# First raw-Bass version of a fused graph layer: layer norm, one-hot adjacency build with GNN and batch norms, quadratic attention, and top-2 mixture-of-experts

A Trainium2 kernel in raw Bass, reviewed for correctness before it was run.

## The reference

~~~python
import numpy as np
import jax
import jax.numpy as jnp
def _softmax(x, axis=-1):
    return jax.nn.softmax(x, axis=axis)
def _gelu(x):
    return jax.nn.gelu(x, approximate=True)
def _silu(x):
    return jax.nn.silu(x)
def _sigmoid(x):
    return jax.nn.sigmoid(x)
def _layernorm(x, axis=-1, eps=1e-05):
    m = jnp.mean(x, axis=axis, keepdims=True)
    v = jnp.var(x, axis=axis, keepdims=True)
    return (x - m) / jnp.sqrt(v + eps)
def _scatter_add(tgt, idx, src, axis=0):
    return tgt.at[idx].add(src)
def _segment_sum(src, seg, n):
    return jax.ops.segment_sum(src, seg, n)
kernel_name = 'mk_gps_d1_gnn_r32_cba17b'
def setup_inputs(seed: int=0):
    np.random.seed(seed)
    _w = jnp.asarray
    def _rec_inputs():
        import jax
        import jax.numpy as jnp
        _gk = jax.random.key(seed)
        x = -8.776e-05 + 1 * jax.random.normal(jax.random.fold_in(_gk, 1), (625, 256), jnp.float32)
        _s = jax.random.randint(jax.random.fold_in(_gk, 2), (10000,), 0, 625, jnp.int32)
        _d = jax.random.randint(jax.random.fold_in(_gk, 3), (10000,), 0, 625, jnp.int32)
        _loop = jnp.arange(625, dtype=jnp.int32)
        src = jnp.concatenate([_s, _d, _loop])
        dst = jnp.concatenate([_d, _s, _loop])
        _o = jnp.argsort(dst, stable=True)
        src = src[_o]
        dst = dst[_o]
        edge_weight = jax.random.uniform(jax.random.fold_in(_gk, 12), (20625,), jnp.float32, 0.0, 0.999998)
        return (x, src, dst, edge_weight)
    x, src, dst, edge_weight = _rec_inputs()
    def _L0_gnn_setup():
        import jax, jax.numpy as jnp
        import numpy as np
        N = 625
        E = 10000
        D_IN = 256
        D_OUT = 256
        BN_EPS = 1e-05
        def _batchnorm(h, gamma, beta):
            mean = jnp.mean(h, axis=0)
            var = jnp.var(h, axis=0)
            return (h - mean) * jax.lax.rsqrt(var + BN_EPS) * gamma + beta
        key = jax.random.key(seed)
        ks = jax.random.split(key, 10)
        x = jax.random.normal(ks[0], (N, D_IN), dtype=jnp.float32)
        edge_index = jax.random.randint(ks[1], (2, E), 0, N, dtype=jnp.int64)
        edge_weight = jax.random.uniform(ks[2], (E,), dtype=jnp.float32)
        s1 = 1.0 / np.sqrt(D_IN)
        s2 = 1.0 / np.sqrt(D_OUT)
        W1 = jax.random.uniform(ks[3], (D_IN, D_OUT), minval=-s1, maxval=s1, dtype=jnp.float32)
        b1 = jax.random.uniform(ks[4], (D_OUT,), minval=-s1, maxval=s1, dtype=jnp.float32)
        g1 = jnp.ones((D_OUT,), jnp.float32)
        be1 = jnp.zeros((D_OUT,), jnp.float32)
        W2 = jax.random.uniform(ks[5], (D_OUT, D_OUT), minval=-s2, maxval=s2, dtype=jnp.float32)
        b2 = jax.random.uniform(ks[6], (D_OUT,), minval=-s2, maxval=s2, dtype=jnp.float32)
        g2 = jnp.ones((D_OUT,), jnp.float32)
        be2 = jnp.zeros((D_OUT,), jnp.float32)
        eps = jnp.zeros((1,), jnp.float32)
        return {'x': x, 'edge_index': edge_index, 'edge_weight': edge_weight, 'W1': W1, 'b1': b1, 'g1': g1, 'be1': be1, 'W2': W2, 'b2': b2, 'g2': g2, 'be2': be2, 'eps': eps}
    _L0_gnn_all = _L0_gnn_setup()
    _L0_gnn_in = {k: v for k, v in _L0_gnn_all.items() if k in ('W1', 'b1', 'g1', 'be1', 'W2', 'b2', 'g2', 'be2', 'eps')}
    del _L0_gnn_all
    def _L0_mix_setup():
        import jax, jax.numpy as jnp
        import numpy as np
        A, Bc, Cc = (0.5, 1.0, 1.0)
        H = 8
        EPS = 1e-12
        def _normalize(t):
            n = jnp.linalg.norm(t, axis=-1, keepdims=True)
            return t / jnp.maximum(n, EPS)
        key = jax.random.key(seed)
        ks = jax.random.split(key, 5)
        B, N, C = (8, 64, 256)
        D = C // H
        x = jax.random.normal(ks[0], (B, N, C), dtype=jnp.float32)
        Wqkv = jax.random.normal(ks[1], (3 * H * D, C), dtype=jnp.float32) * 0.02
        bqkv = jnp.zeros((3 * H * D,), dtype=jnp.float32)
        Wproj = jax.random.normal(ks[2], (C, H * D), dtype=jnp.float32) * 0.02
        bproj = jnp.zeros((C,), dtype=jnp.float32)
        temperature = jnp.ones((1, H, 1, 1), dtype=jnp.float32)
        return {'x': x, 'Wqkv': Wqkv, 'bqkv': bqkv, 'Wproj': Wproj, 'bproj': bproj, 'temperature': temperature}
    _L0_mix_all = _L0_mix_setup()
    _L0_mix_in = {k: v for k, v in _L0_mix_all.items() if k in ('Wqkv', 'bqkv', 'Wproj', 'bproj', 'temperature')}
    del _L0_mix_all
    def _L0_ffn_setup():
        import jax, jax.numpy as jnp
        import numpy as np
        B, T, D, H, E = (16, 128, 256, 512, 8)
        key = jax.random.key(seed)
        ks = jax.random.split(key, 5)
        x = jax.random.normal(ks[0], (B, T, D), dtype=jnp.float32)
        gate_w = jax.random.normal(ks[1], (D, E), dtype=jnp.float32) * 0.02
        gate_b = jnp.zeros((E,), dtype=jnp.float32)
        W1 = jax.random.normal(ks[2], (E, D, H), dtype=jnp.float32) * 0.02
        b1 = jnp.zeros((E, H), dtype=jnp.float32)
        W2 = jax.random.normal(ks[3], (E, H, D), dtype=jnp.float32) * 0.02
        b2 = jnp.zeros((E, D), dtype=jnp.float32)
        return {'x': x, 'gate_w': gate_w, 'gate_b': gate_b, 'W1': W1, 'b1': b1, 'W2': W2, 'b2': b2}
    _L0_ffn_all = _L0_ffn_setup()
    _L0_ffn_in = {k: v for k, v in _L0_ffn_all.items() if k in ('gate_w', 'gate_b', 'W1', 'b1', 'W2', 'b2')}
    del _L0_ffn_all
    return {'x': x, 'src': src, 'dst': dst, 'edge_weight': edge_weight, 'L0_gnn_W1': _L0_gnn_in['W1'], 'L0_gnn_b1': _L0_gnn_in['b1'], 'L0_gnn_g1': _L0_gnn_in['g1'], 'L0_gnn_be1': _L0_gnn_in['be1'], 'L0_gnn_W2': _L0_gnn_in['W2'], 'L0_gnn_b2': _L0_gnn_in['b2'], 'L0_gnn_g2': _L0_gnn_in['g2'], 'L0_gnn_be2': _L0_gnn_in['be2'], 'L0_gnn_eps': _L0_gnn_in['eps'], 'L0_mix_Wqkv': _L0_mix_in['Wqkv'], 'L0_mix_bqkv': _L0_mix_in['bqkv'], 'L0_mix_Wproj': _L0_mix_in['Wproj'], 'L0_mix_bproj': _L0_mix_in['bproj'], 'L0_mix_temperature': _L0_mix_in['temperature'], 'L0_ffn_gate_w': _L0_ffn_in['gate_w'], 'L0_ffn_gate_b': _L0_ffn_in['gate_b'], 'L0_ffn_W1': _L0_ffn_in['W1'], 'L0_ffn_b1': _L0_ffn_in['b1'], 'L0_ffn_W2': _L0_ffn_in['W2'], 'L0_ffn_b2': _L0_ffn_in['b2']}
def reference(x, src, dst, edge_weight, L0_gnn_W1, L0_gnn_b1, L0_gnn_g1, L0_gnn_be1, L0_gnn_W2, L0_gnn_b2, L0_gnn_g2, L0_gnn_be2, L0_gnn_eps, L0_mix_Wqkv, L0_mix_bqkv, L0_mix_Wproj, L0_mix_bproj, L0_mix_temperature, L0_ffn_gate_w, L0_ffn_gate_b, L0_ffn_W1, L0_ffn_b1, L0_ffn_W2, L0_ffn_b2):
    import jax
    import jax.numpy as jnp
    def _L0_gnn_ref(x, edge_index, edge_weight, W1, b1, g1, be1, W2, b2, g2, be2, eps):
        import jax, jax.numpy as jnp
        import numpy as np
        N = 625
        E = 10000
        D_IN = 256
        D_OUT = 256
        BN_EPS = 1e-05
        def _batchnorm(h, gamma, beta):
            mean = jnp.mean(h, axis=0)
            var = jnp.var(h, axis=0)
            return (h - mean) * jax.lax.rsqrt(var + BN_EPS) * gamma + beta
        src = edge_index[0]
        dst = edge_index[1]
        msg = edge_weight[:, None] * x[src]
        agg = jax.ops.segment_sum(msg, dst, num_segments=N)
        out = agg + (1.0 + eps[0]) * x
        h = out @ W1 + b1
        h = _batchnorm(h, g1, be1)
        h = h @ W2 + b2
        h = _batchnorm(h, g2, be2)
        return h
    def _L0_mix_ref(x, Wqkv, bqkv, Wproj, bproj, temperature):
        import jax, jax.numpy as jnp
        import numpy as np
        A, Bc, Cc = (0.5, 1.0, 1.0)
        H = 8
        EPS = 1e-12
        def _normalize(t):
            n = jnp.linalg.norm(t, axis=-1, keepdims=True)
            return t / jnp.maximum(n, EPS)
        B, N, C = x.shape
        D = C // H
        scale = float(D) ** 0.25
        qkv = (x @ Wqkv.T + bqkv).reshape(B, N, 3, H, D)
        qkv = jnp.transpose(qkv, (2, 0, 3, 1, 4))
        q, k, v = (qkv[0], qkv[1], qkv[2])
        q = q * scale
        v1 = jnp.concatenate([jnp.ones((B, H, N, 1), dtype=v.dtype), v], axis=-1)
        qn = _normalize(q) * (scale * temperature)
        kn = _normalize(k) * scale
        vN = v1 / N
        kv_mod = jnp.einsum('bhni,bhnj,bhne->bhije', kn, kn, vN)
        kv = jnp.einsum('bhnd,bhne->bhde', kn, vN)
        vsum = jnp.sum(vN, axis=-2)[:, :, None, :]
        y = A * jnp.einsum('bhni,bhnj,bhije->bhne', qn, qn, kv_mod) + scale ** 2 * Bc * jnp.einsum('bhnd,bhde->bhne', qn, kv) + scale ** 4 * Cc * vsum
        y_norm, y = (y[..., :1], y[..., 1:])
        y = y / y_norm
        out = jnp.transpose(y, (0, 2, 1, 3)).reshape(B, N, H * D)
        return out @ Wproj.T + bproj
    def _L0_ffn_ref(x, gate_w, gate_b, W1, b1, W2, b2):
        import jax, jax.numpy as jnp
        import numpy as np
        B, T, D, H, E = (16, 128, 256, 512, 8)
        Bb, Tt, Dd = x.shape
        Ee = gate_w.shape[1]
        xf = x.reshape(-1, Dd)
        N = xf.shape[0]
        logits = xf @ gate_w + gate_b
        probs = jax.nn.softmax(logits, axis=-1)
        top2_vals, top2_idx = jax.lax.top_k(probs, 2)
        cw = jnp.zeros((N, Ee), dtype=xf.dtype).at[jnp.arange(N)[:, None], top2_idx].add(top2_vals)
        def step(acc, params):
            w1, bb1, w2, bb2, we = params
            h = jax.nn.gelu(xf @ w1 + bb1, approximate=False)
            y = h @ w2 + bb2
            return (acc + we[:, None] * y, None)
        out, _ = jax.lax.scan(step, jnp.zeros_like(xf), (W1, b1, W2, b2, cw.T))
        return out.reshape(Bb, Tt, Dd)
    edge_index = jnp.stack([src, dst])
    xn = _layernorm(x, axis=-1)
    x = x + _L0_gnn_ref(xn, edge_index, edge_weight, L0_gnn_W1, L0_gnn_b1, L0_gnn_g1, L0_gnn_be1, L0_gnn_W2, L0_gnn_b2, L0_gnn_g2, L0_gnn_be2, L0_gnn_eps) + _L0_mix_ref(xn[None], L0_mix_Wqkv, L0_mix_bqkv, L0_mix_Wproj, L0_mix_bproj, L0_mix_temperature)[0]
    x = x + _L0_ffn_ref(_layernorm(x, axis=-1)[None], L0_ffn_gate_w, L0_ffn_gate_b, L0_ffn_W1, L0_ffn_b1, L0_ffn_W2, L0_ffn_b2)[0]
    return x
_drawn_inputs = setup_inputs
def setup_inputs(seed=0):
    import zlib
    import numpy as np
    out = dict(_drawn_inputs(seed))
    spreads = {'L0_gnn_g1': (1.0, 0.2),
     'L0_gnn_be1': (0.0, 0.8),
     'L0_gnn_g2': (1.0, 0.2),
     'L0_gnn_be2': (0.0, 0.1),
     'L0_mix_bqkv': (0.0, 0.387),
     'L0_mix_bproj': (0.0, 0.1),
     'L0_mix_temperature': (1.0, 0.6),
     'L0_ffn_gate_b': (0.0, 0.62),
     'L0_ffn_b1': (0.0, 0.8),
     'L0_ffn_b2': (0.0, 0.452)}
    factors = {'L0_gnn_b1': 8.0,
     'L0_gnn_b2': 8.0,
     'L0_mix_Wqkv': 8.0,
     'L0_mix_Wproj': 2.706,
     'L0_ffn_gate_w': 2.803,
     'L0_ffn_W1': 4.149,
     'L0_ffn_W2': 3.916}
    for name, (base, spread) in spreads.items():
        noise = np.random.default_rng([zlib.crc32(name.encode()), seed]).standard_normal(out[name].shape)
        drawn = base * np.exp(spread * noise) if base else spread * noise
        out[name] = jnp.asarray(drawn.astype(out[name].dtype))
    for name, factor in factors.items():
        out[name] = (out[name] * factor).astype(out[name].dtype)
    return out
~~~

## The kernel

A first version; none has passed the check yet.

The kernel computes the whole layer on one core in fp32, with hand-placed semaphores between the five engines. Sorted edges become one-hot tiles whose matmuls accumulate a dense transposed adjacency in windowed PSUM regions, and a flag-guarded branch handles edges outside their window. Attention is rewritten as a shifted square plus a constant, and its units are interleaved with the GNN linears and batch norms. Experts run in a two-slot loop with weight refill, and each expert's output is added under its top-2 gate weight.

~~~python
from contextlib import ExitStack
import concourse.bass as bass
from concourse import mybir
F32 = mybir.dt.float32
BF16 = mybir.dt.bfloat16
I32 = mybir.dt.int32
ALU = mybir.AluOpType
ACT = mybir.ActivationFunctionType
AX = mybir.AxisListType
RMAX = bass.bass_isa.ReduceOp.max
N = 625
C = 256
NT, R = 5, 125
KC = C // 128
HALF = 313
NP = 2 * HALF
E = 20625
H, D = 8, 32
NX, HID = 8, 512
MC = HID // 128
LN_EPS = 1e-5
TILES_REG = 21
REGIONS = 8
TILES = TILES_REG * REGIONS
REAL_TILES = -(-E // 128)
STEP = 81
WIN = 18
BEFORE = 6
KEYS = WIN * NT
SLOTS = 6
TILE_OFF = [(j * 128 * N) // E for j in range(TILES_REG)]
REG_NODES = TILE_OFF[-1] + WIN
REG_COLS = REG_NODES * NT
AW = STEP * (REGIONS - 1) + REG_NODES
COL = {n: i for i, n in enumerate(["gb1", "gb1_", "gg1", "gg1_", "gbe1", "gbe1_",
                                   "gb2", "gb2_", "gg2", "gg2_", "gbe2", "gbe2_"])}
COL_FB1 = 12
COLS = COL_FB1 + NX * MC
ROW_BQKV, ROW_BPROJ, ROW_GB, ROW_TEMP, ROW_EPS = 0, 768, 1024, 1032, 1040
ROWS = 1041
CST_ID, CST_IOTA, CST_KEY = 0, 128, 256
CST_RANK = CST_KEY + TILES
CST_DST = CST_RANK + NX
CSTS = CST_DST + N
SCALE2 = float(D) ** 0.5
SCALE = float(D) ** 0.25
SHIFT = SCALE2
REST = 2.0 * (float(D) - 0.5 * SCALE2 * SCALE2)
def graph_layer(nc, x, esrc, edst, ew, cst, cols, rows, wqkvT, wprojT, gw1, gw2, gatew, fw1, fw2, fb2, out):
    with ExitStack() as ctx:
        def sb(name, shape, dt=F32):
            return ctx.enter_context(nc.sbuf_tensor(name, shape, dt))
        def sem(name):
            return ctx.enter_context(nc.semaphore(name))
        ps = ctx.enter_context(nc.psum_tensor("ps", [128, 8, 512], F32))
        x_sb = sb("x_sb", [R, NT, C])
        cst_sb = sb("cst_sb", [128, CSTS])
        cols_sb = sb("cols_sb", [128, COLS])
        rows_sb = sb("rows_sb", [128, ROWS])
        src_i = sb("src_i", [128, TILES], I32)
        dst_i = sb("dst_i", [128, TILES], I32)
        w_sb = sb("w_sb", [128, TILES])
        wqkv_sb = sb("wqkv_sb", [128, KC, 3 * C])
        wproj_sb = sb("wproj_sb", [128, KC, C])
        gw1_sb = sb("gw1_sb", [128, KC, C])
        gw2_sb = sb("gw2_sb", [128, KC, C])
        gatew_sb = sb("gatew_sb", [128, KC, NX])
        fb2_sb = sb("fb2_sb", [NX, C])
        fw1_sb = sb("fw1_sb", [128, 2, KC, HID])
        fw2_sb = sb("fw2_sb", [128, 2, MC, C])
        ident = cst_sb[:, CST_ID:CST_ID + 128]
        iota = cst_sb[:, CST_IOTA:CST_IOTA + 128]
        stats = sb("stats", [128, NT, 6])
        mv = sb("mv", [128, NT, 2])
        std = sb("std", [128, NT])
        rstd = sb("rstd", [128, NT])
        xn = sb("xn", [R, NT, C])
        xnT = sb("xnT", [128, KC, NP])
        eps_c = sb("eps_c", [128, 1])
        shift_c = sb("shift_c", [128, 1])
        ones = sb("ones", [128, 32])
        rest_c = sb("rest_c", [128, 1])
        zeros = sb("zeros", [128, 512], BF16)
        srcf = sb("srcf", [128, TILES])
        dstf = sb("dstf", [128, TILES])
        chunk = sb("chunk", [128, TILES])
        srow = sb("srow", [128, TILES])
        key = sb("key", [128, TILES])
        out_lo = sb("out_lo", [128, TILES])
        out_win = sb("out_win", [128, TILES])
        w_out = sb("w_out", [128, TILES])
        any_p = sb("any_p", [128, 1])
        any_all = sb("any_all", [128, 1])
        flag = sb("flag", [128, 1], I32)
        oh_src = sb("oh_src", [128, SLOTS, R])
        oh_dst = sb("oh_dst", [128, SLOTS, KEYS])
        A = sb("A", [R, NT, AW])
        full_dst = sb("full_dst", [128, NP])
        full_src = sb("full_src", [128, R])
        in_chunk = sb("in_chunk", [128, TILES])
        qkv = sb("qkv", [R, NT, 3 * C])
        sq = sb("sq", [R, NT, 2 * C])
        ss = sb("ss", [R, NT, 2 * H])
        nrm = sb("nrm", [R, NT, 2 * H])
        qT = sb("qT", [128, KC, NP])
        kT = sb("kT", [128, KC, N])
        temp2 = sb("temp2", [R, H])
        P = sb("P", [R, 2, 4, HALF])
        vrest = sb("vrest", [128, KC])
        rden = sb("rden", [128, HALF])
        yT = sb("yT", [128, KC, NP])
        eps1 = sb("eps1", [128, 1])
        gT = sb("gT", [128, KC, NP])
        hT = sb("hT", [128, KC, NP])
        bst = sb("bst", [128, KC, 2, 6])
        bmv = sb("bmv", [128, KC, 2])
        bstd = sb("bstd", [128, KC])
        bscale = sb("bscale", [128, KC])
        bshift = sb("bshift", [128, KC])
        btmp = sb("btmp", [128, KC])
        uT = sb("uT", [128, KC, NP])
        acc = sb("acc", [R, NT, C])
        x2n = sb("x2n", [R, NT, C])
        x2T = sb("x2T", [128, KC, NP])
        prob = sb("prob", [R, NT, NX])
        red = sb("red", [R, NT])
        rank1 = sb("rank1", [R, NT, NX])
        top1 = sb("top1", [R, NT, NX])
        rest = sb("rest", [R, NT, NX])
        top2 = sb("top2", [R, NT, NX])
        cw = sb("cw", [R, NT, NX])
        cwe = sb("cwe", [R, NX, NT])
        cwT = sb("cwT", [NX, N])
        act_h = sb("act_h", [128, 2, MC, NP])
        cst_in, rows_in, cols_in, edges_in = (sem(n) for n in ("cst_in", "rows_in", "cols_in", "edges_in"))
        x_in = [sem(f"x_in{t}") for t in range(NT)]
        wqkv_in, wsmall_in = sem("wqkv_in"), sem("wsmall_in")
        fw_in = [sem("fw_in0"), sem("fw_in1")]
        out_done = sem("out_done")
        consts_set = sem("consts_set")
        dve_step = sem("dve_step")
        ln_var, ln_std, xn_ready = sem("ln_var"), sem("ln_std"), sem("xn_ready")
        xT_ps, xT_ready = sem("xT_ps"), sem("xT_ready")
        qkv_ps, qkv_ready = sem("qkv_ps"), sem("qkv_ready")
        ss_ready, nrm_ready, qk_normed = sem("ss_ready"), sem("nrm_ready"), sem("qk_normed")
        qkT_ps, qkT_ready = sem("qkT_ps"), sem("qkT_ready")
        vsum_ps, vrest_ready = sem("vsum_ps"), sem("vrest_ready")
        edges_ready, any_ready, flag_max, flag_ready = (sem(n) for n in ("edges_ready", "any_ready", "flag_max", "flag_ready"))
        slot_free, src_ready, dst_ready = sem("slot_free"), sem("src_ready"), sem("dst_ready")
        region_ps, region_added = sem("region_ps"), sem("region_added")
        full_ready, full_used, full_ps, full_added = (sem(n) for n in ("full_ready", "full_used", "full_ps", "full_added"))
        adj_zeroed, adj_ready, chunk_set = sem("adj_zeroed"), sem("adj_ready"), sem("chunk_set")
        scores_ready, squares_ready, pv_done, y_ready = (
            sem(n) for n in ("scores_ready", "squares_ready", "pv_done", "y_ready"))
        agg_ps, agg_ready = sem("agg_ps"), sem("agg_ready")
        lin_ps, lin_ready, bvar_ready, bstd_ready, bn_ready = (
            sem(n) for n in ("lin_ps", "lin_ready", "bvar_ready", "bstd_ready", "bn_ready"))
        mix_ps, mix_added = sem("mix_ps"), sem("mix_added")
        x2n_ready, x2T_ps, x2T_ready = sem("x2n_ready"), sem("x2T_ps"), sem("x2T_ready")
        gate_ps, logits_ready, exp_ready, cw_ready = sem("gate_ps"), sem("logits_ready"), sem("exp_ready"), sem("cw_ready")
        cwT_ps, cwT_ready, bias_ps = sem("cwT_ps"), sem("cwT_ready"), sem("bias_ps")
        up_ps, gelu_ready, down_ps, down_added = sem("up_ps"), sem("gelu_ready"), sem("down_ps"), sem("down_added")
        block = ctx.enter_context(nc.Block())
        UNITS = 4 * NT
        @block.sync
        def _(sp):
            for t in range(NT):
                sp.dma_start(x_sb[:, t, :], x[t * R:(t + 1) * R, :]).then_inc(x_in[t], 16)
            sp.dma_start(src_i[:, :], esrc[:, :]).then_inc(edges_in, 16)
            sp.dma_start(dst_i[:, :], edst[:, :]).then_inc(edges_in, 16)
            sp.dma_start(w_sb[:, :], ew[:, :]).then_inc(edges_in, 16)
            sp.dma_start(wqkv_sb[:, :, :], wqkvT.rearrange("(k p) n -> p k n", p=128)).then_inc(wqkv_in, 16)
            sp.dma_start(cols_sb[:, :], cols[:, :]).then_inc(cols_in, 16)
            for dst, src in ((wproj_sb, wprojT), (gw1_sb, gw1), (gw2_sb, gw2), (gatew_sb, gatew)):
                sp.dma_start(dst[:, :, :], src.rearrange("(k p) n -> p k n", p=128)).then_inc(wsmall_in, 16)
            sp.dma_start(fb2_sb[:, :], fb2[:, :]).then_inc(wsmall_in, 16)
            for s in range(2):
                sp.dma_start(fw1_sb[:, s], fw1[s].rearrange("(k p) n -> p k n", p=128)).then_inc(fw_in[s], 16)
                sp.dma_start(fw2_sb[:, s], fw2[s].rearrange("(k p) n -> p k n", p=128)).then_inc(fw_in[s], 16)
            with sp.Fori(0, NX // 2 - 1) as i:
                for s in range(2):
                    sp.wait_ge(down_ps, (i * 2 + s + 1) * NT)
                    w1 = fw1[bass.ds(i * 2 + 2 + s, 1)].rearrange("e (k p) n -> p (e k) n", p=128)
                    w2 = fw2[bass.ds(i * 2 + 2 + s, 1)].rearrange("e (k p) n -> p (e k) n", p=128)
                    sp.dma_start(fw1_sb[:, s], w1).then_inc(fw_in[s], 16)
                    sp.dma_start(fw2_sb[:, s], w2).then_inc(fw_in[s], 16)
            for t in range(NT):
                sp.wait_ge(down_added, NX * NT + t + 1)
                sp.dma_start(out[t * R:(t + 1) * R, :], acc[:, t, :]).then_inc(out_done, 16)
            sp.wait_ge(out_done, 16 * NT)
        @block.gpsimd
        def _(pool):
            nc.gpsimd.memset(A[:, :, :], 0.0).then_inc(adj_zeroed, 1)
            pool.wait_ge(any_ready, 1)
            nc.gpsimd.partition_all_reduce(any_all[:, :], any_p[:, :], 128, RMAX).then_inc(flag_max, 1)
        @block.scalar
        def _(act):
            act.dma_start(cst_sb[:, :], cst[:, :]).then_inc(cst_in, 16)
            act.dma_start(rows_sb[:, :], rows.partition_broadcast(128)).then_inc(rows_in, 16)
            act.wait_ge(consts_set, 8)
            act.wait_ge(ln_var, 1)
            nc.scalar.activation(std[0:R, :], mv[0:R, :, 1], ACT.Sqrt, bias=eps_c[0:R, :]).then_inc(ln_std, 1)
            for t in range(NT):
                act.wait_ge(xT_ps, t + 1)
                nc.scalar.copy(xnT[:, :, t * R:(t + 1) * R],
                               ps[:, 2 + t % 2, 0:KC * R].rearrange("p (m r) -> p m r", m=KC)).then_inc(xT_ready, 1)
            act.wait_ge(ss_ready, 1)
            nc.scalar.activation(nrm[:, :, 0:H], ss[:, :, 0:H], ACT.Sqrt, scale=SCALE2).then_inc(nrm_ready, 1)
            nc.scalar.activation(nrm[:, :, H:2 * H], ss[:, :, H:2 * H], ACT.Sqrt).then_inc(nrm_ready, 1)
            for t in range(NT):
                act.wait_ge(qkT_ps, t + 1)
                bank = ps[:, 2 + t % 2, 0:4 * R].rearrange("p (a m r) -> p a m r", a=2, m=KC)
                nc.scalar.copy(qT[:, :, t * R:(t + 1) * R], bank[:, 0]).then_inc(qkT_ready, 1)
                nc.scalar.copy(kT[:, :, t * R:(t + 1) * R], bank[:, 1]).then_inc(qkT_ready, 1)
            def square(u):
                for pair in range(2):
                    act.wait_ge(scores_ready, 2 * u + pair + 1)
                    if u >= 2:
                        act.wait_ge(pv_done, u - 1)
                    nc.scalar.activation(P[:, u % 2, 2 * pair:2 * pair + 2, :],
                                         ps[0:R, 4 + 2 * pair:6 + 2 * pair, 0:HALF], ACT.Square,
                                         bias=shift_c[0:R, :]).then_inc(squares_ready, 1)
            def linear_out(layer):
                for m in range(KC):
                    act.wait_ge(lin_ps, layer * KC + m + 1)
                    if layer == 1 and m == 0:
                        act.wait_ge(bn_ready, 1)
                    b = cols_sb[:, (COL["gb1"] if layer == 0 else COL["gb2"]) + m:][:, 0:1]
                    nc.scalar.activation(hT[:, m, :].rearrange("p (a n) -> p a n", a=2), ps[:, 0:2, 0:HALF],
                                         ACT.Identity, bias=b).then_inc(lin_ready, 1)
            def bn_std(layer):
                act.wait_ge(bvar_ready, layer + 1)
                nc.scalar.activation(bstd[:, :], bmv[:, :, 1], ACT.Sqrt, bias=eps_c[:, :]).then_inc(bstd_ready, 1)
            act.wait_ge(cols_in, 16)
            for u in range(UNITS):
                square(u)
                if u == 4:
                    linear_out(0)
                    bn_std(0)
                if u == 9:
                    linear_out(1)
                    bn_std(1)
            act.wait_ge(ln_var, 2)
            nc.scalar.activation(std[0:R, :], mv[0:R, :, 1], ACT.Sqrt, bias=eps_c[0:R, :]).then_inc(ln_std, 1)
            for t in range(NT):
                act.wait_ge(x2T_ps, t + 1)
                nc.scalar.copy(x2T[:, :, t * R:(t + 1) * R],
                               ps[:, t % 2, 0:KC * R].rearrange("p (m r) -> p m r", m=KC)).then_inc(x2T_ready, 1)
            act.wait_ge(logits_ready, 1)
            nc.scalar.activation(prob[:, :, :], prob[:, :, :], ACT.Exp).then_inc(exp_ready, 1)
            with act.Fori(0, NX // 2) as i:
                for s in range(2):
                    for m in range(MC):
                        g = s * MC + m
                        act.wait_ge(up_ps, i * (2 * MC) + g + 1)
                        b = cols_sb[:, bass.ds(i * (2 * MC) + (COL_FB1 + g), 1)]
                        nc.scalar.activation(act_h[:, s, m, :].rearrange("p (a n) -> p a n", a=2),
                                             ps[:, 2 * (m % 2):2 * (m % 2) + 2, 0:HALF],
                                             ACT.Gelu, bias=b).then_inc(gelu_ready, 1)
        @block.vector
        def _(dve):
            steps = [0]
            def then(ins):
                steps[0] += 1
                ins.then_inc(dve_step, 1)
                dve.wait_ge(dve_step, steps[0])
            nc.vector.memset(eps_c[:, :], LN_EPS).then_inc(consts_set, 1)
            nc.vector.memset(zeros[:, :], 0.0).then_inc(consts_set, 1)
            nc.vector.memset(shift_c[:, :], SHIFT).then_inc(consts_set, 1)
            nc.vector.memset(ones[:, :], 1.0).then_inc(consts_set, 1)
            nc.vector.memset(rest_c[:, :], REST).then_inc(consts_set, 1)
            for buf in (xnT, qT, x2T):
                nc.vector.memset(buf[:, :, N:NP], 0.0).then_inc(consts_set, 1)
            dve.wait_ge(consts_set, 8)
            def row_norm(src, dst, ready, layer):
                for t in range(NT):
                    if layer == 0:
                        dve.wait_ge(x_in[t], 16)
                    last = nc.vector.bn_stats(stats[0:R, t, :], src[:, t, :])
                then(last)
                for t in range(NT):
                    last = nc.vector.bn_aggr(mv[0:R, t, :], stats[0:R, t, :])
                last.then_inc(ln_var, 1)
                dve.wait_ge(ln_std, layer + 1)
                then(nc.vector.reciprocal(rstd[0:R, :], std[0:R, :]))
                for t in range(NT):
                    nc.vector.tensor_scalar(dst[:, t, :], src[:, t, :], mv[0:R, t, 0:1], rstd[0:R, t:t + 1],
                                            ALU.subtract, ALU.mult).then_inc(ready, 1)
            row_norm(x_sb, xn, xn_ready, 0)
            dve.wait_ge(edges_in, 48)
            dve.wait_ge(cst_in, 16)
            nc.vector.tensor_copy(srcf[:, :], src_i[:, :])
            then(nc.vector.tensor_copy(dstf[:, :], dst_i[:, :]))
            then(nc.vector.tensor_scalar(chunk[:, :], srcf[:, :], float(R), None, ALU.is_ge))
            for c in range(2, NT):
                then(nc.vector.scalar_tensor_tensor(chunk[:, :], srcf[:, :], float(c * R), chunk[:, :],
                                                    ALU.is_ge, ALU.add))
            nc.vector.scalar_tensor_tensor(srow[:, :], chunk[:, :], -float(R), srcf[:, :], ALU.mult, ALU.add)
            then(nc.vector.scalar_tensor_tensor(key[:, :], dstf[:, :], float(NT), cst_sb[:, CST_KEY:CST_KEY + TILES],
                                                ALU.mult, ALU.add))
            then(nc.vector.tensor_tensor(key[:, :], key[:, :], chunk[:, :], ALU.add))
            nc.vector.tensor_scalar(out_lo[:, :], key[:, :], 0.0, None, ALU.is_lt).then_inc(edges_ready, 1)
            def add_region(i, r):
                dve.wait_ge(region_ps, i * 2 + r + 1)
                dve.wait_ge(region_added, i * 2 + r + 2)
                cols_ = A[:, :, bass.ds(i * (2 * STEP) + r * STEP, REG_NODES)]
                nc.vector.tensor_tensor(cols_, cols_, ps[0:R, r, 0:REG_COLS].rearrange("p (d c) -> p c d", c=NT),
                                        ALU.add).then_inc(region_added, 1)
            dve.wait_ge(adj_zeroed, 1)
            with dve.Fori(0, REGIONS // 2) as i:
                for j in range(2 * TILES_REG):
                    if j == TILES_REG + 2 * SLOTS:
                        add_region(i, 0)
                    t = i * (2 * TILES_REG) + j
                    dve.wait_ge(slot_free, t + 1)
                    nc.vector.tensor_scalar(oh_src[:, j % SLOTS, :], iota[:, 0:R], srow[:, bass.ds(t, 1)], None,
                                            ALU.is_equal).then_inc(src_ready, 1)
                    nc.vector.tensor_scalar(oh_dst[:, j % SLOTS, :], iota[:, 0:KEYS], key[:, bass.ds(t, 1)],
                                            w_sb[:, bass.ds(t, 1)], ALU.is_equal, ALU.mult).then_inc(dst_ready, 1)
                add_region(i, 1)
            then(nc.vector.scalar_tensor_tensor(out_win[:, :], key[:, :], float(KEYS), out_lo[:, :], ALU.is_ge, ALU.add))
            nc.vector.tensor_tensor(w_out[:, :], out_win[:, :], w_sb[:, :], ALU.mult)
            nc.vector.reduce_max(any_p[:, :], out_win[:, 0:REAL_TILES], AX.X).then_inc(any_ready, 1)
            dve.wait_ge(rows_in, 16)
            for t in range(NT):
                dve.wait_ge(qkv_ps, t + 1)
                nc.vector.tensor_tensor(qkv[:, t, 0:512], ps[0:R, 4 + 2 * (t % 2), 0:512],
                                        rows_sb[0:R, ROW_BQKV:ROW_BQKV + 512], ALU.add)
                nc.vector.tensor_tensor(qkv[:, t, 512:768], ps[0:R, 5 + 2 * (t % 2), 0:256],
                                        rows_sb[0:R, ROW_BQKV + 512:ROW_BQKV + 768], ALU.add).then_inc(qkv_ready, 1)
            dve.wait_ge(qkv_ready, NT)
            then(nc.vector.tensor_tensor(sq[:, :, :], qkv[:, :, 0:512], qkv[:, :, 0:512], ALU.mult))
            nc.vector.tensor_reduce(ss[:, :, :], sq[:, :, :].rearrange("p t (h d) -> p t h d", d=D),
                                    AX.X, ALU.add).then_inc(ss_ready, 1)
            nc.vector.tensor_scalar(temp2[:, :], rows_sb[0:R, ROW_TEMP:ROW_TEMP + H], SCALE2, None, ALU.mult)
            dve.wait_ge(nrm_ready, 2)
            then(nc.vector.tensor_scalar(nrm[:, :, :], nrm[:, :, :], 1e-12, None, ALU.max))
            then(nc.vector.reciprocal(nrm[:, :, :], nrm[:, :, :]))
            nc.vector.tensor_tensor(nrm[:, :, 0:H], nrm[:, :, 0:H],
                                    temp2[:, :].unsqueeze(1).to_broadcast([R, NT, H]), ALU.mult)
            then(nc.vector.tensor_scalar(nrm[:, :, H:2 * H], nrm[:, :, H:2 * H], SCALE, None, ALU.mult))
            for t in range(NT):
                nc.vector.tensor_tensor(qkv[:, t, 0:512].rearrange("p (h d) -> p h d", d=D),
                                        qkv[:, t, 0:512].rearrange("p (h d) -> p h d", d=D),
                                        nrm[:, t, :].unsqueeze(2).to_broadcast([R, 2 * H, D]),
                                        ALU.mult).then_inc(qk_normed, 1)
            dve.wait_ge(vsum_ps, 1)
            nc.vector.tensor_copy(vrest[:, :], ps[:, 1, 0:KC]).then_inc(vrest_ready, 1)
            dve.wait_ge(vrest_ready, 1)
            dve.wait_ge(flag_max, 1)
            nc.vector.tensor_copy(flag[:, :], any_all[:, :]).then_inc(flag_ready, 1)
            dve.wait_ge(flag_ready, 1)
            anyf = dve.value_load(flag[0:1, 0:1], min_val=0, max_val=1)
            with dve.If(anyf > 0):
                for c in range(NT):
                    nc.vector.tensor_scalar(in_chunk[:, :], chunk[:, :], float(c), None,
                                            ALU.is_equal).then_inc(chunk_set, 1)
                    dve.wait_ge(chunk_set, 2 * c + 1)
                    nc.vector.tensor_tensor(in_chunk[:, :], in_chunk[:, :], w_out[:, :], ALU.mult).then_inc(chunk_set, 1)
                    dve.wait_ge(chunk_set, 2 * c + 2)
                    with dve.Fori(0, TILES) as t:
                        dve.wait_ge(full_used, t + c * TILES)
                        nc.vector.tensor_scalar(full_dst[:, 0:N], cst_sb[:, CST_DST:CST_DST + N],
                                                dstf[:, bass.ds(t, 1)], None, ALU.is_equal)
                        nc.vector.tensor_scalar(full_src[:, :], iota[:, 0:R], srow[:, bass.ds(t, 1)],
                                                in_chunk[:, bass.ds(t, 1)], ALU.is_equal,
                                                ALU.mult).then_inc(full_ready, 1)
                    dve.wait_ge(full_ps, c + 1)
                    for a, n0, n1 in ((0, 0, HALF), (1, HALF, N)):
                        nc.vector.tensor_tensor(A[:, c, BEFORE + n0:BEFORE + n1], A[:, c, BEFORE + n0:BEFORE + n1],
                                                ps[0:R, a, 0:n1 - n0], ALU.add).then_inc(full_added, 1)
            nc.vector.tensor_scalar(eps1[:, :], rows_sb[:, ROW_EPS:ROW_EPS + 1], 1.0, None, ALU.add).then_inc(adj_ready, 1)
            dve.wait_ge(adj_ready, 1)
            def combine(grp):
                g, half = grp // 2, grp % 2
                dve.wait_ge(pv_done, NT * (grp + 1))
                then(nc.vector.tensor_scalar(rden[:, :], ps[:, 3, 0:HALF], REST * N, None, ALU.add))
                then(nc.vector.reciprocal(rden[:, :], rden[:, :]))
                nc.vector.scalar_tensor_tensor(yT[:, g, half * HALF:(half + 1) * HALF], ps[:, 2, 0:HALF],
                                               vrest[:, g:g + 1], rden[:, :], ALU.add, ALU.mult).then_inc(y_ready, 1)
            def aggregate():
                for m in range(KC):
                    dve.wait_ge(agg_ps, m + 1)
                    nc.vector.scalar_tensor_tensor(gT[:, m, :].rearrange("p (a n) -> p a n", a=2),
                                                   xnT[:, m, :].rearrange("p (a n) -> p a n", a=2), eps1[:, :],
                                                   ps[:, 0:2, 0:HALF], ALU.mult, ALU.add).then_inc(agg_ready, 1)
            def batch_norm(layer, dst, gcol, becol):
                for m in range(KC):
                    dve.wait_ge(lin_ready, layer * KC + m + 1)
                    nc.vector.bn_stats(bst[:, m, 0, :], hT[:, m, 0:HALF])
                    last = nc.vector.bn_stats(bst[:, m, 1, :], hT[:, m, HALF:N])
                then(last)
                for m in range(KC):
                    last = nc.vector.bn_aggr(bmv[:, m, :], bst[:, m, :, :])
                last.then_inc(bvar_ready, 1)
                dve.wait_ge(bstd_ready, layer + 1)
                then(nc.vector.reciprocal(bscale[:, :], bstd[:, :]))
                then(nc.vector.tensor_tensor(bscale[:, :], bscale[:, :], cols_sb[:, gcol:gcol + KC], ALU.mult))
                then(nc.vector.tensor_tensor(btmp[:, :], bmv[:, :, 0], bscale[:, :], ALU.mult))
                then(nc.vector.tensor_tensor(bshift[:, :], cols_sb[:, becol:becol + KC], btmp[:, :], ALU.subtract))
                for m in range(KC):
                    last = nc.vector.tensor_scalar(dst[:, m, :], hT[:, m, :], bscale[:, m:m + 1], bshift[:, m:m + 1],
                                                   ALU.mult, ALU.add)
                last.then_inc(bn_ready, 1)
            dve.wait_ge(cols_in, 16)
            aggregate()
            combine(0)
            batch_norm(0, uT, COL["gg1"], COL["gbe1"])
            combine(1)
            batch_norm(1, gT, COL["gg2"], COL["gbe2"])
            combine(2)
            for t in range(NT):
                last = nc.vector.tensor_tensor(acc[:, t, :], x_sb[:, t, :], rows_sb[0:R, ROW_BPROJ:ROW_BPROJ + C], ALU.add)
            then(last)
            combine(3)
            for t in range(NT):
                dve.wait_ge(mix_ps, t + 1)
                nc.vector.tensor_tensor(acc[:, t, :], acc[:, t, :], ps[0:R, 2 + t % 4, 0:C],
                                        ALU.add).then_inc(mix_added, 1)
            dve.wait_ge(mix_added, NT)
            row_norm(acc, x2n, x2n_ready, 1)
            dve.wait_ge(gate_ps, 1)
            then(nc.vector.tensor_tensor(prob[:, :, :], ps[0:R, 7, 0:NT * NX].rearrange("p (t e) -> p t e", t=NT),
                                         rows_sb[0:R, ROW_GB:ROW_GB + NX].unsqueeze(1).to_broadcast([R, NT, NX]),
                                         ALU.add))
            def per_row(op_out, a, b, op):
                then(nc.vector.tensor_tensor(op_out, a, b[:, :].unsqueeze(2).to_broadcast([R, NT, NX]), op))
            then(nc.vector.tensor_reduce(red[:, :], prob[:, :, :], AX.X, ALU.max))
            nc.vector.tensor_tensor(prob[:, :, :], prob[:, :, :], red[:, :].unsqueeze(2).to_broadcast([R, NT, NX]),
                                    ALU.subtract).then_inc(logits_ready, 1)
            dve.wait_ge(exp_ready, 1)
            then(nc.vector.tensor_reduce(red[:, :], prob[:, :, :], AX.X, ALU.add))
            then(nc.vector.reciprocal(red[:, :], red[:, :]))
            per_row(prob[:, :, :], prob[:, :, :], red, ALU.mult)
            rank = cst_sb[0:R, CST_RANK:CST_RANK + NX].unsqueeze(1).to_broadcast([R, NT, NX])
            def first_max(src, dst):
                then(nc.vector.tensor_reduce(red[:, :], src[:, :, :], AX.X, ALU.max))
                per_row(rank1[:, :, :], src[:, :, :], red, ALU.is_equal)
                then(nc.vector.tensor_tensor(rank1[:, :, :], rank1[:, :, :], rank, ALU.mult))
                then(nc.vector.tensor_reduce(red[:, :], rank1[:, :, :], AX.X, ALU.max))
                per_row(dst[:, :, :], rank1[:, :, :], red, ALU.is_equal)
            first_max(prob, top1)
            then(nc.vector.scalar_tensor_tensor(rest[:, :, :], top1[:, :, :], -2.0, prob[:, :, :], ALU.mult, ALU.add))
            first_max(rest, top2)
            then(nc.vector.tensor_tensor(top1[:, :, :], top1[:, :, :], top2[:, :, :], ALU.add))
            then(nc.vector.tensor_tensor(cw[:, :, :], top1[:, :, :], prob[:, :, :], ALU.mult))
            nc.vector.tensor_copy(cwe[:, :, :], cw[:, :, :].rearrange("p t e -> p e t")).then_inc(cw_ready, 1)
            dve.wait_ge(cwT_ps, 1)
            nc.vector.tensor_copy(cwT[:, 0:4 * R], ps[0:NX, 7, 0:4 * R])
            nc.vector.tensor_copy(cwT[:, 4 * R:N], ps[0:NX, 6, 0:R]).then_inc(cwT_ready, 1)
            for t in range(NT):
                dve.wait_ge(bias_ps, t + 1)
                nc.vector.tensor_tensor(acc[:, t, :], acc[:, t, :],
                                        ps[0:R, 4 + t % 4, 0:C], ALU.add).then_inc(down_added, 1)
            with dve.Fori(0, NX // 2) as i:
                for s in range(2):
                    for t in range(NT):
                        dve.wait_ge(down_ps, i * (2 * NT) + (s * NT + t + 1))
                        wcol = cwe[:, :, :].rearrange("p e t -> p (e t)")[:, bass.ds(i * (2 * NT) + (s * NT + t), 1)]
                        nc.vector.scalar_tensor_tensor(acc[:, t, :], ps[0:R, 4 + t % 4, 0:C],
                                                       wcol, acc[:, t, :], ALU.mult, ALU.add).then_inc(down_added, 1)
        @block.tensor
        def _(pe):
            pe.sem_inc(slot_free, SLOTS)
            pe.sem_inc(region_added, 2)
            pe.sem_inc(gelu_ready, 2)
            pe.wait_ge(cst_in, 16)
            pe.wait_ge(consts_set, 8)
            for t in range(NT):
                pe.wait_ge(xn_ready, t + 1)
                if t >= 2:
                    pe.wait_ge(xT_ready, t - 1)
                for m in range(KC):
                    last = nc.tensor.transpose(ps[:, 2 + t % 2, m * R:(m + 1) * R],
                                               xn[:, t, m * 128:(m + 1) * 128], ident[0:R, 0:R])
                last.then_inc(xT_ps, 1)
            pe.wait_ge(wqkv_in, 16)
            def project(t):
                pe.wait_ge(xT_ready, t + 1)
                if t >= 2:
                    pe.wait_ge(qkv_ready, t - 1)
                for a, n0, n1 in ((0, 0, 512), (1, 512, 768)):
                    for k in range(KC):
                        last = nc.tensor.matmul(ps[0:R, 4 + 2 * (t % 2) + a, 0:n1 - n0],
                                                xnT[:, k, t * R:(t + 1) * R], wqkv_sb[:, k, n0:n1],
                                                start=(k == 0), stop=(k == KC - 1))
                last.then_inc(qkv_ps, 1)
            project(0)
            project(1)
            with pe.Fori(0, REGIONS // 2) as i:
                for r in range(2):
                    pe.wait_ge(region_added, i * 2 + r + 1)
                    nc.tensor.matmul(ps[0:R, r, 0:REG_COLS], zeros[:, 0:R], zeros[:, 0:REG_COLS],
                                     start=True, stop=False, skip_group_check=True)
                    for j in range(TILES_REG):
                        n = r * TILES_REG + j
                        pe.wait_ge(src_ready, i * (2 * TILES_REG) + (n + 1))
                        pe.wait_ge(dst_ready, i * (2 * TILES_REG) + (n + 1))
                        last = nc.tensor.matmul(ps[0:R, r, TILE_OFF[j] * NT:TILE_OFF[j] * NT + KEYS],
                                                oh_src[:, n % SLOTS, :], oh_dst[:, n % SLOTS, :],
                                                start=False, stop=(j == TILES_REG - 1), skip_group_check=True)
                        last.then_inc(slot_free, 1)
                    nc.tensor.matmul(ps[0:R, r, 0:REG_COLS], zeros[:, 0:R], zeros[:, 0:REG_COLS],
                                     start=False, stop=True, skip_group_check=True).then_inc(region_ps, 1)
            for t in range(2, NT):
                project(t)
            for t in range(NT):
                pe.wait_ge(qk_normed, t + 1)
                if t >= 2:
                    pe.wait_ge(qkT_ready, 2 * (t - 1))
                for a in range(2):
                    for m in range(KC):
                        last = nc.tensor.transpose(ps[:, 2 + t % 2, (a * KC + m) * R:(a * KC + m + 1) * R],
                                                   qkv[:, t, a * C + m * 128:a * C + (m + 1) * 128], ident[0:R, 0:R])
                last.then_inc(qkT_ps, 1)
            pe.wait_ge(region_added, REGIONS + 2)
            for g in range(KC):
                for t in range(NT):
                    last = nc.tensor.matmul(ps[:, 1, g:g + 1], qkv[:, t, 512 + g * 128:512 + (g + 1) * 128],
                                            rest_c[0:R, :], start=(t == 0), stop=(t == NT - 1))
            last.then_inc(vsum_ps, 1)
            pe.wait_ge(vrest_ready, 1)
            pe.wait_ge(flag_ready, 1)
            anyf = pe.value_load(flag[0:1, 0:1], min_val=0, max_val=1)
            with pe.If(anyf > 0):
                for c in range(NT):
                    if c:
                        pe.wait_ge(full_added, 2 * c)
                    for a in range(2):
                        nc.tensor.matmul(ps[0:R, a, 0:HALF], zeros[:, 0:R], zeros[:, 0:HALF],
                                         start=True, stop=False, skip_group_check=True)
                    with pe.Fori(0, TILES) as t:
                        pe.wait_ge(full_ready, t + (c * TILES + 1))
                        for a, n0, n1 in ((0, 0, HALF), (1, HALF, N)):
                            last = nc.tensor.matmul(ps[0:R, a, 0:n1 - n0], full_src[:, :], full_dst[:, n0:n1],
                                                    start=False, stop=False, skip_group_check=True)
                        last.then_inc(full_used, 1)
                    for a in range(2):
                        last = nc.tensor.matmul(ps[0:R, a, 0:HALF], zeros[:, 0:R], zeros[:, 0:HALF],
                                                start=False, stop=True, skip_group_check=True)
                    last.then_inc(full_ps, 1)
            def scores(u):
                g, half, kt = u // (2 * NT), (u // NT) % 2, u % NT
                if u == 0:
                    pe.wait_ge(qkT_ready, 2 * NT)
                for j in range(4):
                    if j % 2 == 0 and u >= 1:
                        pe.wait_ge(squares_ready, 2 * (u - 1) + j // 2 + 1)
                    last = nc.tensor.matmul(ps[0:R, 4 + j, 0:HALF], kT[32 * j:32 * j + 32, g, kt * R:(kt + 1) * R],
                                            qT[32 * j:32 * j + 32, g, half * HALF:(half + 1) * HALF],
                                            start=True, stop=True, tile_position=(32 * j, 0))
                    if j % 2 == 1:
                        last.then_inc(scores_ready, 1)
            def weigh(u):
                g, kt = u // (2 * NT), u % NT
                pe.wait_ge(squares_ready, 2 * (u + 1))
                if kt == 0 and u:
                    pe.wait_ge(y_ready, u // NT)
                for bank, lhs in ((2, None), (3, ones)):
                    for j in range(4):
                        w = ones[0:R, :] if lhs is ones else qkv[:, kt, 512 + g * 128 + 32 * j:512 + g * 128 + 32 * j + 32]
                        last = nc.tensor.matmul(ps[32 * j:32 * j + 32, bank, 0:HALF], w, P[:, u % 2, j, :],
                                                start=(kt == 0), stop=(kt == NT - 1), tile_position=(0, 32 * j))
                last.then_inc(pv_done, 1)
            def aggregate(m):
                if m == 0:
                    pe.wait_ge(adj_ready, 1)
                else:
                    pe.wait_ge(agg_ready, m)
                for a in range(2):
                    for c in range(NT):
                        last = nc.tensor.matmul(ps[:, a, 0:HALF], xn[:, c, m * 128:(m + 1) * 128],
                                                A[:, c, BEFORE + a * HALF:BEFORE + (a + 1) * HALF],
                                                start=(c == 0), stop=(c == NT - 1))
                last.then_inc(agg_ps, 1)
            def linear(layer, w, src, m):
                if m == 0:
                    pe.wait_ge(wsmall_in, 80)
                    pe.wait_ge(agg_ready, KC)
                    if layer:
                        pe.wait_ge(bn_ready, layer)
                        pe.wait_ge(lin_ready, KC)
                else:
                    pe.wait_ge(lin_ready, layer * KC + m)
                for a in range(2):
                    for k in range(KC):
                        last = nc.tensor.matmul(ps[:, a, 0:HALF], w[:, k, m * 128:(m + 1) * 128],
                                                src[:, k, a * HALF:(a + 1) * HALF], start=(k == 0), stop=(k == KC - 1))
                last.then_inc(lin_ps, 1)
            between = {1: lambda: aggregate(0), 2: lambda: aggregate(1),
                       3: lambda: linear(0, gw1_sb, gT, 0), 4: lambda: linear(0, gw1_sb, gT, 1),
                       8: lambda: linear(1, gw2_sb, uT, 0), 9: lambda: linear(1, gw2_sb, uT, 1)}
            scores(0)
            for u in range(UNITS):
                if u + 1 < UNITS:
                    scores(u + 1)
                weigh(u)
                if u in between:
                    between[u]()
            pe.wait_ge(y_ready, 4)
            pe.wait_ge(bn_ready, 2)
            for t in range(NT):
                if t == 4:
                    pe.wait_ge(mix_added, 1)
                o = ps[0:R, 2 + t % 4, 0:C]
                for k in range(KC):
                    nc.tensor.matmul(o, yT[:, k, t * R:(t + 1) * R], wproj_sb[:, k, :], start=(k == 0), stop=False,
                                     skip_group_check=True)
                for m in range(KC):
                    last = nc.tensor.matmul(o[:, m * 128:(m + 1) * 128], gT[:, m, t * R:(t + 1) * R], ident,
                                            start=False, stop=(m == KC - 1), skip_group_check=True)
                last.then_inc(mix_ps, 1)
            for t in range(NT):
                pe.wait_ge(x2n_ready, t + 1)
                if t >= 2:
                    pe.wait_ge(x2T_ready, t - 1)
                for m in range(KC):
                    last = nc.tensor.transpose(ps[:, t % 2, m * R:(m + 1) * R],
                                               x2n[:, t, m * 128:(m + 1) * 128], ident[0:R, 0:R])
                last.then_inc(x2T_ps, 1)
            pe.wait_ge(x2T_ready, NT)
            for t in range(NT):
                for k in range(KC):
                    last = nc.tensor.matmul(ps[0:R, 7, t * NX:(t + 1) * NX], x2T[:, k, t * R:(t + 1) * R],
                                            gatew_sb[:, k, :], start=(k == 0), stop=(k == KC - 1))
            last.then_inc(gate_ps, 1)
            pe.wait_ge(cw_ready, 1)
            for t in range(NT):
                o = ps[0:NX, 7, t * R:(t + 1) * R] if t < 4 else ps[0:NX, 6, 0:R]
                last = nc.tensor.transpose(o, cw[:, t, :], ident[0:R, 0:R])
            last.then_inc(cwT_ps, 1)
            pe.wait_ge(cwT_ready, 1)
            for t in range(NT):
                if t == 4:
                    pe.wait_ge(down_added, 1)
                nc.tensor.matmul(ps[0:R, 4 + t % 4, 0:C], cwT[:, t * R:(t + 1) * R],
                                 fb2_sb[:, :], start=True, stop=True).then_inc(bias_ps, 1)
            with pe.Fori(0, NX // 2) as i:
                for s in range(2):
                    pe.wait_ge(fw_in[s], i * 32 + 32)
                    for m in range(MC):
                        g = s * MC + m
                        pe.wait_ge(gelu_ready, i * (2 * MC) + (g + 1))
                        for k in range(KC):
                            for a in range(2):
                                last = nc.tensor.matmul(ps[:, 2 * (m % 2) + a, 0:HALF],
                                                        fw1_sb[:, s, k, m * 128:(m + 1) * 128],
                                                        x2T[:, k, a * HALF:(a + 1) * HALF],
                                                        start=(k == 0), stop=(k == KC - 1))
                        last.then_inc(up_ps, 1)
                    pe.wait_ge(gelu_ready, i * (2 * MC) + ((s + 1) * MC + 2))
                    for t in range(NT):
                        if t == 0 or t == 4:
                            pe.wait_ge(down_added, i * (2 * NT) + (s * NT + NT + t // 4))
                        for k in range(MC):
                            last = nc.tensor.matmul(ps[0:R, 4 + t % 4, 0:C],
                                                    act_h[:, s, k, t * R:(t + 1) * R], fw2_sb[:, s, k, :],
                                                    start=(k == 0), stop=(k == MC - 1))
                        last.then_inc(down_ps, 1)
def kernel(**inputs):
    import numpy as np
    import concourse.bacc as bacc
    from concourse.bass_utils import run_bass_kernel_spmd
    a = {k: np.asarray(v) for k, v in inputs.items()}
    f32 = np.float32
    def edge_tiles(v, fill):
        pad = np.full(TILES * 128, fill, v.dtype)
        pad[:E] = v
        return np.ascontiguousarray(pad.reshape(TILES, 128).T)
    cst = np.zeros((128, CSTS), f32)
    cst[:, CST_ID:CST_ID + 128] = np.eye(128, dtype=f32)
    cst[:, CST_IOTA:CST_IOTA + 128] = np.arange(128, dtype=f32)
    first = [STEP * (t // TILES_REG) + TILE_OFF[t % TILES_REG] for t in range(TILES)]
    cst[:, CST_KEY:CST_KEY + TILES] = np.array([NT * (BEFORE - f) for f in first], f32)
    cst[:, CST_RANK:CST_RANK + NX] = np.arange(NX, 0, -1, dtype=f32)
    cst[:, CST_DST:CST_DST + N] = np.arange(N, dtype=f32)
    def by_partition(v):
        return v.reshape(-1, 128).T
    cols = np.concatenate([by_partition(a["L0_gnn_" + k]) for k in ("b1", "g1", "be1", "b2", "g2", "be2")]
                          + [by_partition(a["L0_ffn_b1"].reshape(-1))], axis=1)
    rows = np.concatenate([a["L0_mix_bqkv"], a["L0_mix_bproj"], a["L0_ffn_gate_b"],
                           a["L0_mix_temperature"].reshape(-1), a["L0_gnn_eps"]])
    arrays = {
        "x": a["x"], "esrc": edge_tiles(a["src"], 0), "edst": edge_tiles(a["dst"], N - 1),
        "ew": edge_tiles(a["edge_weight"], 0), "cst": cst, "cols": cols, "rows": rows,
        "wqkvT": a["L0_mix_Wqkv"].T, "wprojT": a["L0_mix_Wproj"].T, "gw1": a["L0_gnn_W1"], "gw2": a["L0_gnn_W2"],
        "gatew": a["L0_ffn_gate_w"], "fw1": a["L0_ffn_W1"], "fw2": a["L0_ffn_W2"], "fb2": a["L0_ffn_b2"],
    }
    arrays = {k + "_dram": np.ascontiguousarray(v) for k, v in arrays.items()}
    nc = bacc.Bacc("TRN2", target_bir_lowering=False, num_devices=1)
    args = [nc.dram_tensor(k, v.shape, mybir.dt.from_np(v.dtype), kind="ExternalInput").ap() for k, v in arrays.items()]
    out = nc.dram_tensor("out_dram", (N, C), F32, kind="ExternalOutput").ap()
    graph_layer(nc, *args, out)
    r = run_bass_kernel_spmd(nc, [arrays], core_ids=[0])
    return r.results[0]["out_dram"]
~~~

## The check

The check is the build for the chip, then a run in the instruction-level simulator with its race detector on. The run must end, and the outputs must be finite and agree with the reference within bounds. The ways it can end:

A. it passes
B. a data race: two accesses to the same memory (SBUF, PSUM or DRAM) that nothing orders, a PSUM bank conflict among them
C. a semaphore race: a wait that different increments can meet, or an increment or clear that is not ordered with a wait and can change what the wait sees
D. deadlock or hang: instructions wait on each other for ever, whether the build finds the cycle, the simulator stops, or the run times out
E. NaN or inf turns up in an output or on the way
F. wrong values: finite, but they differ from the reference by more than the check allows
G. a read of memory that was never written or still holds another tile's data, or an access out of bounds
H. the build refuses the kernel: no space, an operand or instruction that the hardware rules do not allow, or a check of the builder such as low-precision accumulation
I. the chip stops the program with an error

## The review, before the run

**Adjacency loop (most intricate).**
- `key` is 5·(dst+6−f)+chunk, and adding `TILE_OFF[j]*NT` gives 5·(dst+6−81·reg)+chunk. `add_region` therefore lands on A column dst+6, which `aggregate` reads from `BEFORE`.
- The last tile ends at 77·5+90=475 columns, inside one bank. The last dynamic slice ends at 567+95=662=`AW`.
- The bf16 zero matmul with `start=True` sets the written bits on all 475 columns before the windows accumulate. This matches the Trainium skill's PSUM page on `first_mm`.
- 42 tiles per trip is a multiple of 6, so `j % SLOTS` and `n % SLOTS` agree over trips. `slot_free` starts at 6, and the wait `t + 1` frees a slot only after its matmul.
- `region_added` starts at 2. PE waits 2i+r+1, which is the previous add from the same bank. DVE waits 2i+r+2, which is its own previous add; the order of the adds matters because windows overlap (95 against 81).
- `add_region(i, 0)` at j=33 needs only tiles already issued, so no cycle forms.
- Pad edges carry weight 0. `REAL_TILES`=162 keeps the tiles made only of padding out of the flag, and tile 161's window [615,633) contains 624.

**Fallback branch.** A fluctuation of a few nodes could take it. `full_used`, `full_ready`, `full_ps` and `full_added` count correctly over 5×168 tiles. Banks 0 and 1 are free after `vrest_ready` and are reused only after `adj_ready`.

**Attention.** 0.5s²+√32·s+32 is half of (s+√32)²+32, so `REST`=32 is right and N cancels. Scores use banks 4–7, released by pairs through `squares_ready`. P is double-buffered through `pv_done`. Banks 2 and 3 wait on `y_ready`. Column tiles write separate quadrants, so each `start` clears only its own bits.

**Interleaving.**
- ACT blocks in `linear_out(0)` after unit 4. PE reaches `linear(0,…,1)` having needed only squares up to unit 4, and `lin_ready` 1 is already produced.
- Unit 9 works the same way. `batch_norm(0)` precedes `combine(1)`, so `linear(1)` at unit 8 gets `bn_ready` 1.
- The layer-1 write to `hT` waits on `bn_ready`, which covers the earlier DVE reads.

**Experts.**
- `gelu_ready` starts at 2, which gives two bank pairs; the wait before the down matmuls needs all four gelus.
- `down_added` starts with 5 bias adds, and the waits at t=0 and t=4 free each bank.
- `fw_in[s]` reaches 32(i+1) only when both DMAs of that trip land, and the refill waits on `down_ps`.
- The output waits 41+t of 45 increments.

**Same-engine reads on DVE.** Chained values use `then`, a wait on DVE's own named increment such as `mix_added`, or an increment that comes back through another engine. `out_lo` has no direct wait, but `src_ready`, PE and `slot_free` order it before `out_win`. `cwe` is ordered through `cw_ready` and `cwT_ps`. `acc` across experts is ordered by PE's `down_added` wait.

**Uninitialised data.** Column 625 of `xnT`, `qT` and `x2T` is zeroed and A is fully memset. Batch statistics read 313+312 real columns only.

**Space.** SBUF comes to about 191 KB per partition, under the limit. PSUM is exactly eight banks. About 73 semaphores are used.

**Numerics.** All data is fp32, apart from the bf16 `zeros`, the int32 edge indices and the int32 `flag`. Norms use population variance. Ties go to the lower index through descending ranks. Softmax subtracts the row maximum.

**Least trusted.** The builder's acceptance of register-offset pointer scalars (`key[:, bass.ds(t, 1)]`, and the gelu bias) and of fp32 matmuls with explicit `tile_position` cannot be proved from the text. The positions do match the operands' start partitions, as the TensorE page requires. No ordering fault was found.

Chances: A 64%, B 8%, C 3%, D 4%, E 2%, F 6%, G 2%, H 10%, I 1%.

Forecast: A

## The result

The version passed the check.

## Why

The pass fits a reading in which each reused buffer is released by a count that works out. One run of the full kernel is shown. No run with a part removed exists, so the slips below are reasoned and not run.

**Adjacency windows.** A bf16 matmul of `zeros` with `start=True` opens each region over 475 columns, and every tile matmul uses `start=False`. Overlapping windows therefore add. Had each tile used `start=True`, it would have cleared the bank's written bits and the next overlap would have replaced earlier sums (not run).

**Adjacency slots and banks.** `pe.sem_inc(slot_free, SLOTS)` gives six credits, and DVE waits for `t + 1`. Tile 6 therefore waits for the matmul of tile 0, which used the same slot. A seventh credit would let DVE overwrite a slot that PE still reads (not run).

`region_added` starts at 2. PE's wait for `i * 2 + r + 1` means that the earlier add from the same bank has finished. DVE's wait for `i * 2 + r + 2` means that its own previous add has finished. The order of successive adds matters because regions start 81 nodes apart and span 95.

**Attention interleaved with the linears.** ACT stops in `linear_out(0)` after `square(4)`. PE issues `scores(5)` and `weigh(4)` using only squares through unit 4, and the second linear needs from ACT only `lin_ready` 1 besides, which ACT can produce from the `lin_ps` 1 issued at unit 3, so no cycle forms. At unit 8, PE needs `bn_ready` 1, and DVE runs `batch_norm(0, ...)` before `combine(1)`. Swapping those two DVE calls would leave DVE waiting for `pv_done` 10, ACT waiting in `bn_std(0)` for `bvar_ready` 1, and PE waiting at unit 5, in `scores(6)`, for squares that ACT computes after `bn_std(0)` (not run).

**P and the output banks.** `act.wait_ge(pv_done, u - 1)` holds back the overwrite of `P[:, u % 2]` until `weigh(u - 2)` is done. `pe.wait_ge(y_ready, u // NT)` keeps banks 2 and 3 until `combine` has read them.

**Experts.** `gelu_ready` starts at 2. Before the down matmuls PE waits for `(s + 1) * MC + 2` plus the trip base, which requires all four gelus. `act_h[:, s]` is rewritten only after a later `up_ps`, and PE issues that after the down matmuls that read the slot.

Bias adds bring `down_added` to 5. The waits at `t == 0` and `t == 4` then release banks 4 to 7, and also order each `acc` update after the previous one.

The weights of a slot are refilled only after `down_ps` counts that expert's five groups. PE passed its `fw_in[s]` wait before those groups, so increments from different trips cannot mix.

**Numbers.** With s = qn·kn, half of [(s + √32)² + 32] equals 0.5s² + √32·s + 32, the reference's weight. The factors 1/2 and 1/N cancel in the division. The padded column of `xnT`, `qT` and `x2T` is zeroed, and the batch statistics read 313 + 312 real columns.

**Not settled.** Nothing shown says whether the inputs took the `anyf > 0` branch. If they did not, its loops and the `full_*` counts were built but not executed. The margin by which the values met the bounds is also not shown.

## On a chip

The Trainium skill's page "ScalarE: Activation LUTs" gives `Sqrt` a loose generation budget and advises measuring, and the kernel uses `Sqrt` in every norm. On PSUM the code leaves less to chance, because every accumulation group opens with `start=True` and the four row-tiled score matmuls go to four different banks. No chip run is shown.

## The review in hindsight

The forecast was right. What decided it was counting each semaphore from its starting credit, such as "`region_added` starts at 2", and following ACT, PE and DVE through units 4, 8 and 9 for a cycle.

One sentence is loose: "`lin_ready` 1 is already produced". When PE reaches that wait, ACT may not have produced it. What holds is that ACT can produce it without further help from PE, since `lin_ps` 1 was issued at unit 3 and `square(4)` needs only scores and a `weigh(2)` already issued. The conclusion is unchanged.

The review also passed over the reuse of `act_h` in the next trip. It is safe through PE's program order and `up_ps`, but it deserved a line.

The doubts listed as least trusted, register-offset pointer scalars and `tile_position` on fp32 matmuls, are answered by the pass: the build accepted both.

## What to carry to other kernels

In a hand-synchronised pipeline, write down each semaphore's starting credit and check what each wait then proves about the previous user of that slot or bank, over every trip. Where several engines interleave phases, walk each engine's program order up to every blocking wait and confirm that the increment can come without work that itself depends on that wait. For overlapping PSUM windows in one bank, open the bank once per accumulation and accumulate with no further start flag until it is read out, because a start flag clears the written bits of the whole bank in the quadrants written.
